# A change to a kernel

A Trainium2 kernel in raw Bass. Each change is traced through the code before it is run; then its result is given, and at the end why.

## The inputs

From the reference program:

~~~python
kernel_name = 'mk_seq_preln_d1_jaxref_r4_13ca23'
~~~

The reference program's inputs, by name, type and shape:

~~~text
L0_attn_x: float32 [8, 512, 256]
L0_attn_wq: float32 [256, 256]
L0_attn_wk: float32 [256, 256]
L0_attn_wv: float32 [256, 256]
L0_attn_wo: float32 [256, 256]
L0_attn_wg1: float32 [256, 128]
L0_attn_wg2: float32 [128, 256]
L0_attn_norm_w: float32 [256]
L0_ffn_centroids: float32 [8, 256]
L0_ffn_ln_g: float32 [8, 256]
L0_ffn_ln_b: float32 [8, 256]
L0_ffn_w1: float32 [8, 1024, 256]
L0_ffn_b1: float32 [8, 1024]
L0_ffn_w2: float32 [8, 256, 1024]
L0_ffn_b2: float32 [8, 256]
~~~

## The kernel

This version passes the check below. Parts that the changes do not touch are left out, as marked.

~~~python
from contextlib import ExitStack
from collections import namedtuple
import numpy as np
import concourse.bass as bass
from concourse import mybir
ALU = mybir.AluOpType
ACT = mybir.ActivationFunctionType
F32 = mybir.dt.float32
BF16 = mybir.dt.bfloat16
F32R = mybir.dt.float32r
I32 = mybir.dt.int32
U8 = mybir.dt.uint8
AX_X = mybir.AxisListType.X
P = 128
# ... lines 15 to 19 left out
def number(s):
    return s.half * s.of + s.par
def need(eng, sem, per, s, k):
    base = per * s.par + k + 1
    if not isinstance(s.half, int):
        eng.wait_ge(sem, s.half * (s.of * per) + base)
    elif s.of * per * s.half + base > 1:
        eng.wait_ge(sem, s.of * per * s.half + base)
# ... lines 28 to 30 left out
def build_program(nc, x, wq, wk, wv, wo, wg1, wg2, norm_w, centroids_t, ln_g, ln_b, w1_t, b1, w2_t, b2, out):
    NSEQ, T, D = x.shape
    G1 = wg1.shape[1]
    E = b2.shape[0]
    F = w1_t.shape[1] // (E * (D // P))
    TJ = T // P
    DC = D // P
    H = D // P
    NCH = H * TJ
    FC = F // P
# ... lines 41 to 45 left out
    MASKED = 5
# ... lines 47 to 51 left out
    EARLY = NSEQ - 3
    SLOTS = 4
    NA = 3 * SLOTS
    PAIRS = NCH // 2
    LAST = (TILES - 1) // SLOTS
    assert EARLY * T > E * (P - 1) + (NA - 1) * P
# ... lines 58 to 60 left out
    with ctx:
        def sb(name, shape, dt):
            return ctx.enter_context(nc.sbuf_tensor(name, shape, dt))
        def sem(name):
            return ctx.enter_context(nc.semaphore(name))
        w2_sb = sb("w2_sb", [P, E * FC * D], F32)
# ... lines 67 to 73 left out
            def take(self, n):
                self.at += n
                assert self.at <= self.end, (self.at, self.end)
                return arena[:, self.at - n:self.at]
# ... lines 78 to 81 left out
        x_sb = [lay.take(TJ * D) for _ in range(2)]
# ... lines 83 to 87 left out
        kq, decay, v_sb, gate, attn_t = ([None, None] for _ in range(5))
# ... lines 89 to 107 left out
        x_res = lay.take(TJ * D)
# ... lines 109 to 114 left out
        lay3 = Layout(0, dead_at)
        w1_now = [lay3.take(DC * F) for _ in range(SLOTS)]
        gathered = [lay3.take(RW + 2)[:, 0:RW] for _ in range(SLOTS)]
        h_sb = lay3.take(F)
        h_act = lay3.take(F)
# ... lines 120 to 130 left out
        rest_e = lay2.take(E)
        small = lay2.take(10 * E)
        ntile_i = lay2.take(2 * E).bitcast(I32)
        ge_f = lay2.take(TS * E)
        by_ge = lay2.take(TS * E)
# ... lines 136 to 148 stand in the diff
        b_col = sb("b_col", [P, E * DC], F32)
        b1_col = sb("b1_col", [P, E * FC], F32)
        aff = sb("aff", [P, TJ * E], F32)
        iota_e = sb("iota_e", [P, E], F32)
        iota_t = sb("iota_t", [P, TS], F32)
        iota_p = sb("iota_p", [P, 1], F32)
        minus_half = sb("minus_half", [P, 2 * TJ], F32)
        tile_expert = sb("tile_expert", [P, TS], I32)
# ... lines 157 to 167 left out
        bank_a = [ctx.enter_context(nc.psum_tensor(f"bank_a{i}", [P, 512], F32)) for i in range(2)]
# ... lines 169 to 172 left out
        s_xres = sem("xres_loaded")
        s_row_out = [sem(f"rows_stored{i}") for i in range(2)]
# ... lines 175 to 177 left out
        s_small = sem("small_loaded")
        s_w1 = [sem(f"w1_loaded{i}") for i in range(SLOTS)]
        s_w2 = sem("w2_loaded")
        s_b2 = sem("b2_loaded")
# ... lines 182 to 214 left out
        s_at0 = sem("attn_diag_set")
# ... lines 216 to 218 left out
        s_pick = sem("level_picked")
# ... lines 220 to 223 left out
        s_state = sem("state_ready")
        s_o = sem("o_done")
        s_og = sem("o_gated")
# ... lines 227 to 230 left out
        s_x1 = sem("x1_ready")
# ... lines 232 to 244 left out
        s_r = sem("tile_table_step")
        s_idx = sem("indices_ready")
        s_put = sem("put_ready")
        s_rows = [sem(f"rows_gathered{i}") for i in range(SLOTS)]
        s_zt = sem("z_transposed")
        s_xl = sem("xl_ready")
        s_h = sem("h_done")
        s_hb = sem("h_biased")
        s_hr = sem("h_ready")
# ... lines 254 to 256 left out
        s_out = [sem(f"rows_out{i}") for i in range(SLOTS)]
        s_mask = sem("mask_made")
        def tiles(buf, w=D):
            return buf.rearrange("p (j d) -> p j d", d=w)
# ... lines 261 to 271 left out
        def keys(buf, h=None):
            n = PAIRS if h is None else PAIRS // H
            return strided(buf, 0 if h is None else h * n * PAIR, [PAIR, n], [K_ODD - K_EVEN, 2], [1, P])
# ... lines 275 to 297 left out
        x_t = x.rearrange("b (j p) d -> b p j d", p=P)
        def seq_rows(ap, s):
            if isinstance(s.half, int):
                return ap[number(s)]
            return ap[bass.ds(number(s), 1)].squeeze(0)
        def need_apart(eng, sem, per, s, k):
            need(eng, sem, per, s, k)
            eng.sem_inc(s_held, 1)
        def column(buf, t):
            if isinstance(t.half, int):
                return buf[:, number(t):number(t) + 1]
            return buf[:, bass.ds(number(t), 1)]
# ... lines 310 to 313 left out
        def expert_of(t):
            if isinstance(t.half, int):
                return tile_expert[0:1, number(t):number(t) + 1]
            return tile_expert[0:1, bass.ds(number(t), 1)]
# ... lines 318 to 325 left out
        LAST_BUT_ONE, LAST_SEQ = Step(NSEQ // 2 - 1, 0, 2), Step(NSEQ // 2 - 1, 1, 2)
        def tile(n):
            return Step(n // SLOTS, n % SLOTS, SLOTS)
        def rounds(eng, turn):
            with eng.Fori(NA // SLOTS, LAST - 1) as r:
                for i in range(SLOTS):
                    turn(Step(r, i, SLOTS))
            for i in range((LAST - 1) * SLOTS, TILES):
                turn(Step(i // SLOTS, i % SLOTS, SLOTS))
        def exists(t):
            return not isinstance(t.half, int) or number(t) < TILES
        @block.sync
        def _(sp):
            sp.dma_start(tiles(x_sb[0]), x_t[0]).then_inc(s_x[0], 16)
            sp.dma_start(wk_sb.rearrange("p (c n) -> p c n", c=DC), wk.rearrange("(c p) n -> p c n", p=P)).then_inc(s_wqk, 16)
            sp.dma_start(wq_sb.rearrange("p (c n) -> p c n", c=DC), wq.rearrange("(c p) n -> p c n", p=P)).then_inc(s_wqk, 16)
            sp.dma_start(tiles(x_sb[1]), x_t[1]).then_inc(s_x[1], 16)
            sp.dma_start(wo_sb.rearrange("p (c n) -> p c n", c=DC), wo.rearrange("(c p) n -> p c n", p=P)).then_inc(s_wo_in, 16)
            sp.dma_start(norm_col[:, :], norm_w).then_inc(s_wo_in, 16)
            sp.dma_start(cent_sb[:, :], centroids_t).then_inc(s_small, 16)
            sp.dma_start(g_col[:, :], ln_g).then_inc(s_small, 16)
            sp.dma_start(b_col[:, :], ln_b).then_inc(s_small, 16)
            sp.dma_start(b1_col[:, :], b1).then_inc(s_small, 16)
            for e in range(E):
                w = slice(e * FC * D, (e + 1) * FC * D)
                sp.dma_start(w2_sb[:, w], w2_t[:, w]).then_inc(s_w2, 16)
            def step(a, b, c, nxt):
                ahead = before(nxt, -1) if nxt is not None else None
# ... lines 354 to 362 stand in the diff
                    need(sp, s_state, 5, c, 5)
                    need(sp, s_dz, H, b, H)
# ... lines 365 to 370 stand in the diff
                    sp.wait_ge(s_idx, 1 if number(t) < NA else 3)
                e = sp.value_load(expert_of(t), min_val=0, max_val=E - 1)
# ... lines 373 to 379 stand in the diff
        @block.gpsimd
        def _(pool):
            start_at_one(pool, [*s_ve.values(), *s_neg.values(), *s_rstd.values(), *s_shift.values(), s_sloti, s_tree, s_qk, s_q0, s_bscale])
            made = 0
            def own(ins):
                nonlocal made
# ... lines 386 to 400 left out
            pool.memset(skip[:, 0:NA], 0)
# ... lines 402 to 423 left out
            def norm(n, s):
                need_apart(pool, s_mom[n], TJ, s, TJ)
                pool.tensor_scalar(neg_mean[n][:, :], mom[n][:, :, 0], -1.0, None, ALU.mult).then_inc(s_neg[n], 1)
                pool.tensor_scalar(var_eps[n][:, :], mom[n][:, :, 1], EPS, None, ALU.add).then_inc(s_ve[n], 1)
# ... lines 428 to 432 left out
            def double_norm(s):
                need_apart(pool, s_mom["u"], TJ, s, TJ)
                pool.tensor_scalar(neg_mean["u"][:, :], mom["u"][:, :, 0], -1.0, None, ALU.mult).then_inc(s_neg["u"], 1)
                pool.tensor_scalar(var_eps["u"][:, 0:TJ], mom["u"][:, :, 1], EPS, None, ALU.add).then_inc(s_ve["u"], 1)
                pool.tensor_scalar(var_eps["u"][:, TJ:2 * TJ], mom["u"][:, :, 1], 1.0 + EPS, EPS * EPS, ALU.mult,
                                   ALU.add).then_inc(s_ve["u"], 1)
# ... lines 439 to 442 left out
                pool.tensor_tensor(shift["u"][:, :].rearrange("p (two j) -> p two j", two=2),
                                   neg_mean["u"][:, :].unsqueeze(1).broadcast_to([P, 2, TJ]),
                                   rstd["u"][:, :].rearrange("p (two j) -> p two j", two=2), ALU.mult).then_inc(s_shift["u"], 1)
                pool.tensor_scalar(base_scale[:, :], rstd["u"][:, 0:TJ], 1.0, None, ALU.add).then_inc(s_bscale, 1)
            def scatter_rows(c):
                n = number(c)
                need(pool, s_slot, 2, c, 2)
                pool.tensor_copy(slot_i[:, n * TJ:(n + 1) * TJ], slot_f[:, n * TJ:(n + 1) * TJ]).then_inc(s_sloti, 1)
                need_apart(pool, s_sloti, 1, c, 1)
                need_apart(pool, s_zn, TJ, c, TJ)
                need_apart(pool, s_base, TJ, c, TJ)
                need_apart(pool, s_alpha, 1, c, 1)
                for j in range(TJ):
                    t = n * TJ + j
# ... lines 457 to 473 stand in the diff
                    need(pool, s_f0, H, a, H)
                    need(pool, s_state, 5, before(a, 2), 5)
                    for l in range(1, LEVELS + 1):
                        if l > 1:
# ... lines 478 to 484 left out
                if c is not None:
# ... lines 486 to 489 left out
                if a is None:
                    need(pool, s_on, TJ, b, 0)
                    norm("o", b)
                if nxt is not None:
                    need(pool, s_xn, TJ, nxt, 0)
                    norm("x", nxt)
                if a is not None:
                    need(pool, s_o, 2, before(a, 2), 2)
                    pool.tensor_tensor(queries(kq[a.par]), q_raw.rearrange("p (m s) -> p m s", s=2 * P),
                                       tree(dec, 0).rearrange("p (m s) -> p m s", s=2 * P), ALU.mult).then_inc(s_q0, 1)
            def gather(n):
                p = n % SLOTS
                need(pool, s_yo, 1, Step(n // SLOTS - 1, p, SLOTS), 1)
                pool.indirect_dma_start(out=gathered[p].bitcast(I32), out_offset=None, in_=rows,
                                        in_offset=bass.IndirectOffsetOnAxis(ap=take_idx[:, n:n + 1], axis=0)).then_inc(s_rows[p], 16)
            def target(n):
                p = n % SLOTS
                pool.wait_ge(s_rows[p], 16 * (n // SLOTS) + 16)
                pool.tensor_scalar(put_of[:, n:n + 1], gathered[p][:, 2 * D + 1:2 * D + 2], skip[:, n:n + 1], None, ALU.add).then_inc(s_put, 1)
            def scatter(n):
                p = n % SLOTS
                pool.wait_ge(s_put, n + 1)
                need(pool, s_yo, 1, Step(n // SLOTS, p, SLOTS), 1)
                pool.indirect_dma_start(out=out, out_offset=bass.IndirectOffsetOnAxis(ap=put_of[:, n:n + 1], axis=0),
                                        in_=y_out[p], in_offset=None, bounds_check=N - 1, oob_is_err=False).then_inc(s_out[p], 16)
            def turn(n):
                target(n)
                if n + SLOTS < TILES:
                    pool.wait_ge(s_put, n + 1)
                    gather(n + SLOTS)
                scatter(n)
            norm("x", Step(0, 0, 2))
# ... lines 522 to 532 stand in the diff
            for n in range(NA - SLOTS, TILES):
                turn(n)
            for p in range(SLOTS):
                pool.wait_ge(s_out[p], 16 * ((TILES - p + SLOTS - 1) // SLOTS))
        @block.scalar
        def _(act):
            start_at_one(act, [s_wide, s_mix, s_xn, s_f, s_on, s_xnt, s_k, s_qs, s_g1, s_v, s_gate, s_kt, s_ont, s_x1t, s_alpha, s_zn, s_base, s_xl, s_hr])
# ... lines 540 to 552 left out
            def wide_pick(b, l):
                h = 2 ** l
                need(act, s_lev, H * LEVELS, b, H * l + H)
                if l == MASKED:
                    need(act, s_at0, H, b, H)
# ... lines 558 to 562 left out
            def normed(n, dst, src, s, j, done):
                act.activation(dst, tiles(src)[:, j], ACT.Identity, bias=shift[n][:, j:j + 1],
                               scale=rstd[n][:, j:j + 1]).then_inc(done, 1)
            def x_norm(a):
                need(act, s_shift["x"], 1, a, 1)
                need(act, s_tp, DC, a, 0)
                for j in range(TJ):
                    normed("x", tiles(xn)[:, j], x_sb[a.par], a, j, s_xn)
            def xn_copy(a, i):
# ... lines 572 to 574 left out
                copy(xn_t[:, i * T:(i + 1) * T], bank_a[i][:, :]).then_inc(s_xnt, 1)
            def k_sigmoid(a, h):
# ... lines 577 to 579 left out
                act.activation(keys(kq[a.par], h), split_chunks(bank_a[h][:, :]), ACT.Sigmoid).then_inc(s_k, 1)
# ... lines 581 to 586 left out
            def q_sigmoid(a, h):
# ... lines 588 to 591 left out
                act.activation(q_raw[:, h * T:(h + 1) * T], bank_a[h][:, :], ACT.Sigmoid).then_inc(s_qs, 1)
            def o_norm(c, j):
                need(act, s_shift["o"], 1, c, 1)
                normed("o", tiles(o_sb)[:, j], o_sb, c, j, s_on)
# ... lines 596 to 600 left out
            def g1_copy(a):
                need(act, s_g1z, 1, a, 1)
                copy(g1_t, bank_a[0][:, :]).then_inc(s_g1, 1)
# ... lines 604 to 613 left out
            def v_copy(a, i):
                if i == 0:
                    need(act, s_o, 2, before(a, 2), 2)
                need(act, s_vz, 2, a, i + 1)
                copy(v_sb[a.par][:, i * 512:(i + 1) * 512], bank_a[1 - i][:, :]).then_inc(s_v, 1)
            def gate_sigmoid(a, i):
                if i == 0:
                    need(act, s_og, 2, before(a, 2), 2)
                need(act, s_gz, 2, a, i + 1)
                act.activation(gate[a.par][:, i * 512:(i + 1) * 512], bank_a[1 - i][:, :], ACT.Sigmoid).then_inc(s_gate, 1)
            def alphas(c):
                need(act, s_best, 1, c, 1)
                act.activation(tiles(row_sb, RW)[:, :, 2 * D], aff_best[:, :], ACT.Sigmoid)
                n = number(c)
                copy(tiles(row_sb, RW)[:, :, 2 * D + 1], ids[:, n * TJ:(n + 1) * TJ]).then_inc(s_alpha, 1)
            def rows_of(c):
                need(act, s_shift["u"], 1, c, 1)
                need(act, s_bscale, 1, c, 1)
                n = number(c)
                if n > 0:
                    act.wait_ge(s_row_out[n > EARLY], 16 * TJ * (n - EARLY if n > EARLY else n))
                for j in range(TJ):
                    act.activation(tiles(row_sb, RW)[:, j, 0:D], tiles(x1)[:, j], ACT.Identity,
                                   bias=shift["u"][:, TJ + j:TJ + j + 1],
                                   scale=rstd["u"][:, TJ + j:TJ + j + 1]).then_inc(s_zn, 1)
                    act.activation(tiles(row_sb, RW)[:, j, D:2 * D], tiles(x1)[:, j], ACT.Identity,
                                   bias=shift["u"][:, j:j + 1], scale=base_scale[:, j:j + 1]).then_inc(s_base, 1)
            def step(a, b, c, nxt):
                def of(s, f, *args):
                    if s is not None:
# ... lines 644 to 651 left out
                if b is not None:
# ... lines 653 to 655 left out
                if b is not None:
# ... lines 657 to 659 left out
                of(a, k_sigmoid, 1)
                of(a, one_minus_k, 0)
                of(b, mix, 4, 0)
                of(a, q_sigmoid, 0)
                of(c, o_copy, 0)
# ... lines 665 to 670 stand in the diff
                of(b, wide_pick, 5)
                of(a, q_sigmoid, 1)
                of(b, wide_pick, 6)
                of(b, k_tok_copies)
                of(a, g1_copy)
                of(a, v_copy, 0)
                of(a, v_copy, 1)
# ... lines 678 to 683 stand in the diff
                of(c, rows_of)
                of(c, alphas)
            def gains(t):
                if isinstance(t.half, int):
                    act.wait_ge(s_idx, 1 if number(t) < NA else 3)
                e = act.value_load(expert_of(t), min_val=0, max_val=E - 1)
                need(act, s_zt, 1, t, 1)
                need(act, s_h, 2, before(t, 2), 2)
                for i in range(DC):
                    act.activation(xl_t[t.par % 2][:, i * P:(i + 1) * P], bank_b[0][:, i * P:(i + 1) * P], ACT.Identity,
                                   bias=b_col[:, bass.ds(e * DC + i, 1)], scale=g_col[:, bass.ds(e * DC + i, 1)]).then_inc(s_xl, 1)
            def relu(t):
                need(act, s_ye, 1, t, 0)
                for i in range(2):
                    need(act, s_hb, 2, t, i + 1)
                    w = slice(i * F // 2, (i + 1) * F // 2)
                    act.activation(h_act[:, w], h_sb[:, w], ACT.Relu).then_inc(s_hr, 1)
            def turn(t):
                relu(t)
                if exists(before(t, -2)):
# ... lines 704 to 727 stand in the diff
        def _(pe):
            start_at_one(pe, [s_tp, s_kz, s_qz, s_g1z, s_vz, s_gz, s_dz, s_lev, s_k7, s_kv, s_o, s_ot, s_y, s_t2, s_affz, s_rank, s_zt, s_h, s_ye])
            def level(b, l, h):
                buf = kq[b.par]
                if l == 0:
                    need(pe, s_q0, 1, b, 1)
                need(pe, s_mix, 2 * H * LEVELS, b, 2 * (H * l + h + 1))
                if l <= MASKED + 1:
                    need(pe, s_pick, 2 * MASKED, b, 2 * max(l - 1, 0))
# ... lines 737 to 740 left out
            def transposes(a, i):
                need(pe, s_xn, TJ, a, TJ)
                need(pe, s_at0, H, a, 0)
                for j in range(TJ):
                    m = pe.transpose(bank_a[i][:, j * P:(j + 1) * P], tiles(xn)[:, j, i * P:(i + 1) * P], ident[:, :])
# ... lines 746 to 749 left out
            def k_proj(a, h, i):
                need(pe, s_xnt, DC, a, max(h, i) + 1)
                m = channels(wk_sb, D, h, bank_a[h], i)
                if i == DC - 1:
                    m.then_inc(s_kz, 1)
            def q_proj(a, h, i):
                need(pe, s_k, H, a, h + 1)
                m = channels(wq_sb, D, h, bank_a[h], i)
                if i == DC - 1:
                    m.then_inc(s_qz, 1)
            def g1_proj(a, i):
                need(pe, s_q, H, a, 1)
                m = channels(wg1_sb, G1, 0, bank_a[0], i)
                if i == DC - 1:
                    m.then_inc(s_g1z, 1)
            def v_proj(a, half):
# ... lines 766 to 769 left out
                for j in range(2):
                    for i in range(DC):
                        t0 = i * T + (2 * half + j) * P
                        m = pe.matmul(bank_a[1 - half][:, j * D:(j + 1) * D], xn_t[:, t0:t0 + P], wv_sb[:, i * D:(i + 1) * D],
                                      start=(i == 0), stop=(i == DC - 1))
                m.then_inc(s_vz, 1)
            def gate_proj(a, half):
                need(pe, s_g1, 1, a, 1)
                need(pe, s_v, 2, a, half + 1)
                for j in range(2):
                    t0 = (2 * half + j) * P
                    m = pe.matmul(bank_a[1 - half][:, j * D:(j + 1) * D], g1_t[:, t0:t0 + P], wg2_sb[:, :], start=True, stop=True)
                m.then_inc(s_gz, 1)
            def diagonal(a, h):
                need(pe, s_qk, 1, a, 1)
                need(pe, s_gate, 2, a, h + 1)
                pe.matmul(bank_a[1 - h][:, :], ones[:, :], qk[:, h * T:(h + 1) * T], start=True, stop=True).then_inc(s_dz, 1)
            def k_transposes(b):
                need(pe, s_up, 2 * H * LEVELS, b, 2 * H * LEVELS)
                need(pe, s_og, 2, b, 0)
# ... lines 790 to 807 left out
            def outputs(b, half, between=None):
                need(pe, s_pick, 2 * MASKED, b, 2 * MASKED)
                need(pe, s_wide, 6, b, 6)
                need(pe, s_state, 5, b, 5)
                for c in (2 * half, 2 * half + 1):
                    for h in range(H):
# ... lines 814 to 820 left out
                        if (c % 2, h) == (1, H - 1):
                            m.then_inc(s_o, 1)
                        if between is not None:
                            between(2 * (c * H + h))
                            between(2 * (c * H + h) + 1)
            def o_transposes(c, i):
                if i == 0:
                    need(pe, s_aff, 1, c, 0)
                else:
                    need(pe, s_x1t, DC, c, 0)
                    need(pe, s_slot, 2, c, 0)
                for j in range(TJ):
                    need(pe, s_on, TJ, c, TJ if i else j + 1)
                    m = pe.transpose(bank_c[i][:, j * P:(j + 1) * P], tiles(o_sb)[:, j, i * P:(i + 1) * P], ident[:, :])
                m.then_inc(s_ot, 1)
# ... lines 836 to 843 left out
            def x1_transposes(c):
                need(pe, s_x1, 2, c, 2)
                for i in range(DC):
                    for j in range(TJ):
                        m = pe.transpose(bank_c[i][:, j * P:(j + 1) * P], tiles(x1)[:, j, i * P:(i + 1) * P], ident[:, :])
# ... lines 849 to 857 left out
            def ranks(c):
                need(pe, s_route, 6, c, 6)
                need(pe, s_x1t, DC, c, DC)
                if number(c) in (EARLY - 1, NSEQ - 1):
                    pe.matmul(bank_c[1][:, E * TJ:E * (TJ + 1)], ones[:, :], upto5[:, :, TJ], start=True, stop=True).then_inc(s_total, 1)
                pe.matmul(bank_c[1][:, 0:E * TJ], earlier, hot5[:, :, 1:TJ + 1], start=True, stop=False)
                pe.matmul(bank_c[1][:, 0:E * TJ], ones[:, :], upto5[:, :, 0:TJ], start=False, stop=True).then_inc(s_rank, 1)
            def step(a, b, c, nxt):
                def of(s, f, *args):
                    if s is not None:
                        f(s, *args)
                if b is not None and isinstance(b.half, int) and number(b) == 0:
                    pe.wait_ge(s_wo, DC)
                    pe.wait_ge(s_small, 64)
# ... lines 872 to 874 left out
                if c is not None and isinstance(c.half, int) and number(c) == 0:
# ... lines 876 to 880 left out
                if c is not None and number(c) > 0:
                    ranks(before(c, 1))
                of(a, k_proj, 0, 0)
                of(b, level, 1, 0)
# ... lines 885 to 890 stand in the diff
                of(a, q_proj, 0, 0)
                of(b, level, 3, 0)
                of(a, q_proj, 0, 1)
# ... lines 894 to 899 stand in the diff
                of(c, out_proj, 0, 0)
                of(b, level, 5, 0)
                of(c, out_proj, 0, 1)
                of(b, level, 5, 1)
                of(c, out_proj, 1, 0)
                of(b, level, 6, 0)
# ... lines 906 to 911 stand in the diff
                of(b, k_transposes)
                of(a, g1_proj, 1)
                of(b, key_values)
                of(a, v_proj, 0)
                of(a, v_proj, 1)
                of(a, gate_proj, 0)
                if a is None:
# ... lines 919 to 925 left out
                if b is not None:
                    outputs(b, 0, None if c is None else lambda n: affinity(c, n))
                of(a, diagonal, 1)
                of(b, outputs, 1)
            def z_transposes(t):
                p = t.par
                pe.wait_ge(s_rows[p], t.half * 16 + 16)
                need(pe, s_xl, DC, t, 0)
# ... lines 934 to 943 stand in the diff
                        m = pe.matmul(bank_a[k // 4][:, k % 4 * P:(k % 4 + 1) * P], w1_now[t.par][:, i * F + k * P:i * F + (k + 1) * P],
                                      xl_t[t.par % 2][:, i * P:(i + 1) * P], start=(i == 0), stop=(i == DC - 1))
                    if k % 4 == 3:
                        m.then_inc(s_h, 1)
            def down(t):
                p = t.par % 2
                if isinstance(t.half, int):
                    pe.wait_ge(s_idx, 1 if number(t) < NA else 3)
                e = pe.value_load(expert_of(t), min_val=0, max_val=E - 1)
                need(pe, s_yb, 1, before(t, 2), 1)
                for k in range(FC):
                    if k % 4 == 0:
                        need(pe, s_hr, 2, t, k // 4 + 1)
                    m = pe.matmul(bank_l[p][:, 0:D], h_act[:, k * P:(k + 1) * P], w2_sb[:, bass.ds(e * (FC * D) + k * D, D)],
                                  start=(k == 0), stop=(k == FC - 1))
                m.then_inc(s_ye, 1)
            def turn(t):
                if exists(before(t, -1)):
                    up(before(t, -1))
                if exists(before(t, -2)):
                    z_transposes(before(t, -2))
                down(t)
            pe.wait_ge(s_const, 1)
# ... lines 967 to 995 stand in the diff
        def _(dve):
            start_at_one(dve, [*s_stat.values(), *s_mom.values(), s_f0, s_q, s_up, s_pick, s_state, s_og,
                               s_x1, s_at0, s_aff, s_best, s_route, s_slot, s_hb, s_yb, s_yo])
            def sums(n, src, js):
                for j in js:
                    dve.bn_stats(stat[n][:, j, :], tiles(src)[:, j]).then_inc(s_stat[n], 1)
            def moments(n, s):
                need(dve, s_shift[n], 1, s, 0)
                for j in range(TJ):
                    need_apart(dve, s_stat[n], TJ, s, j + 1)
# ... lines 1006 to 1021 left out
            def pick(b, l):
                if l == 0:
                    need_apart(dve, s_at0, H, b, H)
                else:
                    need_apart(dve, s_pick, 2 * MASKED, b, 2 * l)
                for odd in range(2):
# ... lines 1028 to 1030 left out
                    dve.copy_predicated(picked(attn_t[b.par], l, odd), mask, scores.rearrange("p m (n h) -> p m n h", h=2 ** l)).then_inc(s_pick, 1)
            def attn_diagonal(a, h):
                need(dve, s_o, 2, before(a, 2), 2)
                need(dve, s_dz, H, a, h + 1)
                dve.tensor_tensor(attn_t[a.par][:, h * T:(h + 1) * T].rearrange("p (n t) -> p n t", t=P),
                                  bank_a[1 - h][:, :].rearrange("p (n t) -> p n t", t=P),
                                  ident[:, :].unsqueeze(1).broadcast_to([P, TJ, P]), ALU.mult).then_inc(s_at0, 1)
            def affinities(c):
                need(dve, s_rstd["u"], 1, c, 1)
                need(dve, s_affz, 1, c, 1)
                dve.tensor_tensor(by_e(aff[:, :]), by_e(bank_c[0][:, 0:TJ * E]),
                                  rstd["u"][:, 0:TJ].unsqueeze(2).broadcast_to([P, TJ, E]), ALU.mult).then_inc(s_aff, 1)
# ... lines 1043 to 1045 left out
            def route(c):
                def over_e(ap):
                    return ap.unsqueeze(2).broadcast_to([P, TJ, E])
                def over_j(ap):
                    return ap.unsqueeze(1).broadcast_to([P, TJ, E])
# ... lines 1051 to 1053 left out
                dve.scalar_tensor_tensor(out=by_e(is_max), in0=by_e(is_max), scalar=-float(E), in1=over_j(iota_e[:, :]),
                                         op0=ALU.mult, op1=ALU.add).then_inc(s_route, 1)
# ... lines 1056 to 1061 left out
                dve.scalar_tensor_tensor(out=hot5[:, :, 1:TJ + 1].rearrange("p e j -> p j e"), in0=over_j(iota_e[:, :]),
                                         scalar=-float(E), in1=over_e(first), op0=ALU.add, op1=ALU.is_equal).then_inc(s_route, 1)
                need(dve, s_route, 6, c, 5)
                dve.tensor_tensor_scan(out=upto, data0=carry, data1=hot, initial=0.0, op0=ALU.mult, op1=ALU.add).then_inc(s_route, 1)
# ... lines 1066 to 1084 left out
            def tile_experts(t0, n):
# ... lines 1086 to 1090 left out
                dve.tensor_copy(tile_expert[:, t0:t0 + n], picked_e).then_inc(s_idx, 1)
# ... lines 1092 to 1101 left out
            def early_tables():
                tile_counts(region_e, 0)
                tile_experts(0, NA)
                tile_rows(region_e, NA)
                dve.tensor_scalar(take_idx[:, 0:NA], column_of(4, NA), row_at[:, 1:2], None, ALU.add).then_inc(s_idx, 1)
                own(dve.tensor_scalar(t_upto, t_upto, float(NA), None, ALU.min))
                own(dve.tensor_tensor(rest_e[:, 1:E], t_upto[:, 1:E], t_upto[:, 0:E - 1], ALU.subtract))
                own(dve.tensor_copy(rest_e[:, 0:1], t_upto[:, 0:1]))
                own(dve.scalar_tensor_tensor(out=rest_e, in0=rest_e, scalar=float(P), in1=region_e, op0=ALU.mult, op1=ALU.add))
            def last_tables(part):
                n = TS - NA
                number_1, sum_last, row, last_row, beyond = (column_of(i, n) for i in (0, 3, 4, 5, 6))
                if part == 0:
                    tile_counts(rest_e, P - 1)
                    tile_experts(NA, n)
                elif part == 1:
                    tile_rows(rest_e, n)
                    own(dve.tensor_scalar(row, row, row_at[:, 1:2], None, ALU.add))
                else:
                    own(dve.tensor_tensor(d_last[:, 0:E - 1], end_e[:, 1:E], end_e[:, 0:E - 1], ALU.subtract))
                    own(dve.tensor_scalar(last_e[:, 0:1], end_e[:, 0:1], -1.0, None, ALU.add))
                    own(dve.tensor_tensor(table(by_ge, n), table(ge_f, n), over_tiles(d_last[:, 0:E - 1], n), ALU.mult))
                    own(dve.tensor_reduce(sum_last, table(by_ge, n), AX_X, ALU.add))
                    own(dve.tensor_scalar(last_row, sum_last, last_e[:, 0:1], None, ALU.add))
                    dve.tensor_tensor(take_idx[:, NA:TS], row, last_row, ALU.min).then_inc(s_idx, 1)
                    own(dve.scalar_tensor_tensor(out=beyond, in0=iota_t[:, 0:n], scalar=1.0, in1=number_1, op0=ALU.add, op1=ALU.subtract))
                    own(dve.scalar_tensor_tensor(out=row, in0=beyond, scalar=float(P), in1=row, op0=ALU.mult, op1=ALU.add))
                    own(dve.tensor_tensor(row, row, last_row, ALU.is_gt))
                    dve.tensor_scalar(skip[:, NA:TS], row, float(SKIP), None, ALU.mult).then_inc(s_idx, 1)
            def slots(c):
                n = number(c)
                need(dve, s_rank, 1, c, 1)
                if n in (EARLY - 1, NSEQ - 1):
# ... lines 1135 to 1139 left out
                dve.tensor_reduce(slot_f[:, n * TJ:(n + 1) * TJ], by_e(place), AX_X, ALU.add).then_inc(s_slot, 1)
            def centre():
                dve.wait_ge(s_csum, 1)
                cent = cent_sb[:, :].rearrange("p (c e) -> p c e", e=E)
                dve.scalar_tensor_tensor(out=cent, in0=bank_c[0][:, 0:E].unsqueeze(1).broadcast_to([P, DC, E]), scalar=-1.0 / D,
                                         in1=cent, op0=ALU.mult, op1=ALU.add).then_inc(s_cent, 1)
# ... lines 1146 to 1150 left out
            def q_mult(a, h):
                need(dve, s_qs, H, a, h + 1)
                dve.tensor_tensor(q_raw[:, h * T:(h + 1) * T], bank_a[h][:, :], q_raw[:, h * T:(h + 1) * T],
                                  ALU.mult).then_inc(s_q, 1)
            def residual(c, half):
                need(dve, s_y, 2, c, half + 1)
                if half == 0:
                    dve.wait_ge(s_xres, number(c) * 16 + 16)
# ... lines 1159 to 1162 left out
                dve.tensor_tensor(x1[:, w], bank_c[half][:, :], x_res[:, w], ALU.add).then_inc(s_x1, 1)
            def states(b):
                need(dve, s_kv, 2, b, 1)
                f7 = tree(decay[b.par], LEVELS)
                dve.tensor_copy(state[:, 0:D], bank_b[0][:, 0:D]).then_inc(s_state, 1)
                for c in range(1, TJ - 1):
                    for h in range(H):
                        n = c * H + h
                        if h == 0:
                            need(dve, s_state, 5, b, 2 * c - 1)
                        if n == 4:
                            need(dve, s_kv, 2, b, 2)
                        dve.scalar_tensor_tensor(out=state[:, n * P:(n + 1) * P], in0=state[:, (n - H) * P:(n - H + 1) * P],
                                                 scalar=f7[:, h * TJ + c:h * TJ + c + 1],
                                                 in1=bank_b[n // 4][:, n % 4 * P:(n % 4 + 1) * P],
                                                 op0=ALU.mult, op1=ALU.add).then_inc(s_state, 1)
            def gating(b, i):
                if i == 0:
                    need(dve, s_gate, 2, b, 2)
                    need(dve, s_ot, DC, b, 0)
                need(dve, s_o, 2, b, i + 1)
# ... lines 1184 to 1189 stand in the diff
                        f(s, *args)
                def output(b, affinities_of=None, diagonal_of=None):
                    of(diagonal_of, attn_diagonal, 0)
                    of(b, gating, 0)
                    if b is not None:
                        need(dve, s_og, 2, b, 1)
# ... lines 1196 to 1199 left out
                def level(l):
                    of(b, update, l, 0)
                    if 0 < l <= MASKED:
# ... lines 1203 to 1205 left out
                if c is not None and b is not None:
                    need(dve, s_og, 2, c, 2)
# ... lines 1208 to 1210 left out
                if c is not None and number(c) > 0:
# ... lines 1212 to 1220 left out
                if c is not None:
                    for half in range(2):
                        residual(c, half)
                        if a is None:
                            need(dve, s_x1, 2, c, half + 1)
                            sums("u", x1, (2 * half, 2 * half + 1))
                of(a, q_mult, 1)
                if c is not None:
                    if a is not None:
                        need(dve, s_x1, 2, c, 2)
                        sums("u", x1, range(TJ))
# ... lines 1232 to 1237 stand in the diff
                    sums("o", o_sb, (2, 3))
                    moments("o", b)
                    return
                of(b, states)
                of(nxt, x_stats)
                if nxt is None:
                    early_tables()
                if b is not None and c is None:
# ... lines 1246 to 1248 left out
                if b is None:
                    dve.wait_ge(s_mask, 1)
                    dve.tensor_copy(masks[:, :].rearrange("p (l m s) -> p l m s", m=PAIRS, s=HALF),
                                    mask_f.rearrange("p (l s) -> p l s", s=HALF).unsqueeze(2).broadcast_to([P, 2 * LEVELS, PAIRS, HALF])).then_inc(s_mask, 1)
                    dve.wait_ge(s_mask, 2)
            x_stats(Step(0, 0, 2))
            dve.wait_ge(s_wo_in, 32)
            for i in range(DC):
# ... lines 1257 to 1272 stand in the diff
                need(dve, s_ye, 1, t, 1)
                need(dve, s_yo, 1, t, 0)
                dve.tensor_tensor(y_sb, bank_l[p % 2][:, 0:D], b2_sb[:, bass.ds(e * D, D)], ALU.add).then_inc(s_yb, 1)
                need(dve, s_yb, 1, t, 1)
                if not isinstance(t.half, int) or t.half > 0:
                    dve.wait_ge(s_out[p], t.half * 16)
                dve.scalar_tensor_tensor(out=y_out[p], in0=y_sb, scalar=gathered[p][:, 2 * D:2 * D + 1],
                                         in1=gathered[p][:, D:2 * D], op0=ALU.mult, op1=ALU.add).then_inc(s_yo, 1)
            def turn(t):
                one = before(t, -1) if exists(before(t, -1)) else None
                if one is not None:
                    bias_h(one, 0)
                if not isinstance(t.half, int) or number(t) > 0:
                    finish(before(t, 1))
                if one is not None:
# ... lines 1288 to 1312 stand in the diff
def kernel(**inputs):
    import concourse.bacc as bacc
    from concourse.bass_utils import run_bass_kernel_spmd
    def columns(a):
# ... lines 1317 to 1322 left out
    E, F, D = g["ffn_w1"].shape
    arrays = {
# ... lines 1325 to 1331 left out
        "b2": g["ffn_b2"],
# ... lines 1333 to 1341 left out
~~~

## The check

Each version is built for the chip and then run in the instruction-level simulator with its race detector on. The run must end, and the outputs must be finite and agree with the reference within bounds. A version can fail by a data race, a semaphore race, a deadlock, NaN or inf, wrong values, a read of memory that it has not written, or a refusal by the build. The simulator fills memory that was never written with NaN and refuses most reads of bytes that still belong to an earlier tile.

## Change 1, to the kernel above

~~~diff
--- before.py
+++ after.py
@@ -136,13 +136,13 @@
         per_tile = lay2.take(7 * TS)
         k_mix = [sb(f"k_mix{i}", [P, PAIRS * P], F32)[:, :] for i in range(2)]
         b2_sb = lay3.take(E * D)
+        xl_t = [lay3.take(DC * P) for _ in range(2)]
         ident = sb("ident", [P, P], F32)
         ones = sb("ones", [P, P], F32)
         masks = sb("masks", [P, LEVELS * NCH * HALF], U8)
         y_out = [k_mix[i // 2][:, i % 2 * D:(i % 2 + 1) * D] for i in range(SLOTS)]
         over_masks = masks[:, :].bitcast(F32)
-        xl_t = [over_masks[:, i * DC * P:(i + 1) * DC * P] for i in range(2)]
-        y_sb = over_masks[:, 2 * DC * P:2 * DC * P + D]
+        y_sb = over_masks[:, 0:D]
         norm_col = sb("norm_col", [P, DC], F32)
         cent_sb = sb("cent_sb", [P, DC * E], F32)
         g_col = sb("g_col", [P, E * DC], F32)
@@ -354,9 +354,6 @@
                 if ahead is not None and number(ahead) < NSEQ:
                     need_apart(sp, s_xn, TJ, a, TJ)
                     sp.dma_start(tiles(x_sb[ahead.par]), seq_rows(x_t, ahead)).then_inc(s_x[ahead.par], 16)
-                if b is not None:
-                    need_apart(sp, s_x1, 2, b, 0)
-                    sp.dma_start(tiles(x_res), seq_rows(x_t, b)).then_inc(s_xres, 16)
                 if a is None:
                     need(sp, s_o, 2, c, 2)
                     need(sp, s_og, 2, c, 2)
@@ -365,6 +362,10 @@
                     need(sp, s_q0, 1, b, 1)
                     for n in range(SLOTS):
                         fetch_w1(tile(n))
+                    sp.dma_start(b2_sb, b2.rearrange("e f -> (e f)").partition_broadcast(P)).then_inc(s_b2, 16)
+                if b is not None:
+                    need_apart(sp, s_x1, 2, b, 0)
+                    sp.dma_start(tiles(x_res), seq_rows(x_t, b)).then_inc(s_xres, 16)
             def fetch_w1(t):
                 p = t.par
                 if isinstance(t.half, int):
@@ -373,7 +374,6 @@
                 need(sp, s_h, 2, before(t, SLOTS), 2)
                 sp.dma_start(w1_now[p], w1_t[:, bass.ds(e * (DC * F), DC * F)]).then_inc(s_w1[p], 16)
             pipeline(sp, step)
-            sp.dma_start(b2_sb, b2.rearrange("e f -> (e f)").partition_broadcast(P)).then_inc(s_b2, 16)
             for n in range(SLOTS, NA):
                 fetch_w1(tile(n))
             rounds(sp, fetch_w1)
@@ -457,17 +457,21 @@
                     pool.indirect_dma_start(out=rows, out_offset=bass.IndirectOffsetOnAxis(ap=slot_i[:, t:t + 1], axis=0),
                                             in_=tiles(row_sb, RW)[:, j].bitcast(I32), in_offset=None).then_inc(s_row_out[n >= EARLY], 16)
             def step(a, b, c, nxt):
+                if a is None:
+                    pool.wait_ge(s_idx, 2)
+                    need(pool, s_o, 2, c, 2)
+                    need(pool, s_og, 2, c, 2)
+                    need(pool, s_state, 5, c, 5)
+                    pool.wait_ge(s_row_out[0], 16 * TJ * EARLY)
+                    for n in range(2):
+                        gather(n)
                 if c is not None and b is not None:
                     need(pool, s_on, TJ, c, 0)
                     norm("o", c)
                 if c is not None and number(c) > 0:
                     scatter_rows(before(c, 1))
                 if a is None:
-                    pool.wait_ge(s_idx, 2)
-                    need(pool, s_o, 2, c, 2)
-                    need(pool, s_state, 5, c, 5)
-                    pool.wait_ge(s_row_out[0], 16 * TJ * EARLY)
-                    for n in range(SLOTS):
+                    for n in range(2, SLOTS):
                         gather(n)
                 if a is not None:
                     dec = decay[a.par]
@@ -522,11 +526,12 @@
             make_masks()
             pipeline(pool, step)
             scatter_rows(LAST_BUT_ONE)
+            turn(0)
             double_norm(LAST_SEQ)
-            for n in range(4):
+            for n in range(1, 5):
                 turn(n)
             scatter_rows(LAST_SEQ)
-            for n in range(4, NA - SLOTS):
+            for n in range(5, NA - SLOTS):
                 turn(n)
             pool.wait_ge(s_row_out[1], 16 * TJ * (NSEQ - EARLY))
             pool.wait_ge(s_idx, 5)
@@ -665,6 +670,9 @@
                 of(b, mix, 4, 1)
                 of(c, o_copy, 1)
                 of(a, one_minus_k, 1)
+                if a is None:
+                    act.wait_ge(s_small, 64)
+                    gains(tile(0))
                 for l in (5, 6):
                     for h in range(H):
                         of(b, mix, l, h)
@@ -678,6 +686,8 @@
                 of(a, gate_sigmoid, 0)
                 of(c, x1_copies)
                 of(a, gate_sigmoid, 1)
+                if a is None:
+                    relu(tile(0))
                 of(nxt, x_norm)
                 of(a, mix, 0, 0)
                 of(a, mix, 0, 1)
@@ -704,24 +714,21 @@
                     gains(before(t, -2))
             x_norm(Step(0, 0, 2))
             pipeline(act, step)
-            act.wait_ge(s_small, 64)
-            need(act, s_pick, 2 * MASKED, LAST_SEQ, 2 * MASKED)
-            gains(tile(0))
             gains(tile(1))
             for j in range(TJ):
                 o_norm(LAST_SEQ, j)
-            relu(tile(0))
+            gains(tile(2))
+            relu(tile(1))
             for i in range(DC):
                 o_copy(LAST_SEQ, i)
-            gains(tile(2))
-            turn(tile(1))
-            relu(tile(2))
+            gains(tile(3))
+            turn(tile(2))
             x1_copies(LAST_SEQ)
-            gains(tile(4))
+            turn(tile(3))
             rows_of(LAST_SEQ)
-            turn(tile(3))
+            turn(tile(4))
             alphas(LAST_SEQ)
-            for n in range(4, NA):
+            for n in range(5, NA):
                 turn(tile(n))
             rounds(act, turn)
         @block.tensor
@@ -885,6 +892,9 @@
                 of(a, k_proj, 0, 1)
                 of(b, level, 1, 1)
                 of(a, k_proj, 1, 0)
+                if a is None:
+                    need(pe, s_og, 2, c, 2)
+                    z_transposes(tile(0))
                 of(b, level, 2, 0)
                 of(a, k_proj, 1, 1)
                 of(b, level, 2, 1)
@@ -894,6 +904,9 @@
                 of(b, level, 3, 1)
                 of(c, o_transposes, 0)
                 of(c, o_transposes, 1)
+                if a is None:
+                    need(pe, s_at0, H, b, H)
+                    up(tile(0), range(FC // 2))
                 of(b, level, 4, 0)
                 of(a, q_proj, 1, 0)
                 of(b, level, 4, 1)
@@ -906,6 +919,8 @@
                 of(c, out_proj, 1, 1)
                 of(b, level, 6, 1)
                 of(a, q_proj, 1, 1)
+                if a is None:
+                    up(tile(0), range(FC // 2, FC))
                 if b is None:
                     pe.wait_ge(s_wvg, 48)
                 of(a, g1_proj, 0)
@@ -934,10 +949,10 @@
                 for i in range(DC):
                     m = pe.transpose(bank_b[0][:, i * P:(i + 1) * P], gathered[p][:, i * P:(i + 1) * P], ident[:, :])
                 m.then_inc(s_zt, 1)
-            def up(t):
+            def up(t, ks=range(FC)):
                 need(pe, s_xl, DC, t, DC)
                 pe.wait_ge(s_w1[t.par], t.half * 16 + 16)
-                for k in range(FC):
+                for k in ks:
                     if k % 4 == 0:
                         need(pe, s_hb, 2, before(t, 1), k // 4 + 1)
                     for i in range(DC):
@@ -967,29 +982,29 @@
             pe.wait_ge(s_wqk, 32)
             pipeline(pe, step)
             c = LAST_SEQ
-            need(pe, s_og, 2, c, 2)
-            z_transposes(tile(0))
+            need(pe, s_og, 2, c, 1)
             z_transposes(tile(1))
-            ranks(LAST_BUT_ONE)
-            need(pe, s_at0, H, c, H)
-            up(tile(0))
-            o_transposes(c, 0)
-            o_transposes(c, 1)
             pe.wait_ge(s_w2, 16 * E)
             need(pe, s_pick, 2 * MASKED, c, 2 * MASKED)
             need(pe, s_wide, 6, c, 6)
-            turn(tile(0))
+            down(tile(0))
+            ranks(LAST_BUT_ONE)
+            up(tile(1))
+            z_transposes(tile(2))
+            o_transposes(c, 0)
+            o_transposes(c, 1)
+            turn(tile(1))
             for half in range(2):
                 for j in range(2):
                     out_proj(c, half, j)
-            turn(tile(1))
+            turn(tile(2))
             x1_transposes(c)
-            turn(tile(2))
+            turn(tile(3))
             for n in range(DC * TJ):
                 affinity(c, n)
-            turn(tile(3))
+            turn(tile(4))
             ranks(c)
-            for n in range(4, NA):
+            for n in range(5, NA):
                 turn(tile(n))
             rounds(pe, turn)
         @block.vector
@@ -1184,6 +1199,16 @@
                 w = slice(i * 512, i * 512 + 512)
                 dve.scalar_tensor_tensor(out=o_sb[:, w], in0=bank_b[i][:, :], scalar=QSCALE, in1=gate[b.par][:, w],
                                          op0=ALU.mult, op1=ALU.mult).then_inc(s_og, 1)
+            def bias_h(t, n):
+                if isinstance(t.half, int) and n == 0:
+                    dve.wait_ge(s_idx, 1 if number(t) < NA else 3)
+                e = dve.value_load(expert_of(t), min_val=0, max_val=E - 1)
+                need(dve, s_hr, 2, t, 0)
+                need(dve, s_h, 2, t, n + 1)
+                b = b1_col[:, bass.ds(e * FC + n * FC // 2, FC // 2)]
+                dve.tensor_tensor(h_sb[:, n * 512:(n + 1) * 512].rearrange("p (k t) -> p k t", t=P),
+                                  bank_a[n][:, :].rearrange("p (k t) -> p k t", t=P),
+                                  b.unsqueeze(2).broadcast_to([P, FC // 2, P]), ALU.add).then_inc(s_hb, 1)
             def step(a, b, c, nxt):
                 def of(s, f, *args):
                     if s is not None:
@@ -1232,6 +1257,8 @@
                     moments("u", c)
                 if a is None:
                     states(b)
+                    for n in range(2):
+                        bias_h(tile(0), n)
                     output(b, c)
                     route(c)
                     need(dve, s_og, 2, b, 2)
@@ -1257,16 +1284,6 @@
                 dve.tensor_scalar(wo_sb[:, i * D:(i + 1) * D], wo_sb[:, i * D:(i + 1) * D], norm_col[:, i:i + 1], None,
                                   ALU.mult).then_inc(s_wo, 1)
             pipeline(dve, step)
-            def bias_h(t, n):
-                if isinstance(t.half, int) and n == 0:
-                    dve.wait_ge(s_idx, 1 if number(t) < NA else 3)
-                e = dve.value_load(expert_of(t), min_val=0, max_val=E - 1)
-                need(dve, s_hr, 2, t, 0)
-                need(dve, s_h, 2, t, n + 1)
-                b = b1_col[:, bass.ds(e * FC + n * FC // 2, FC // 2)]
-                dve.tensor_tensor(h_sb[:, n * 512:(n + 1) * 512].rearrange("p (k t) -> p k t", t=P),
-                                  bank_a[n][:, :].rearrange("p (k t) -> p k t", t=P),
-                                  b.unsqueeze(2).broadcast_to([P, FC // 2, P]), ALU.add).then_inc(s_hb, 1)
             def finish(t):
                 p = t.par
                 e = dve.value_load(expert_of(t), min_val=0, max_val=E - 1)
@@ -1288,25 +1305,28 @@
                     bias_h(one, 1)
             c = LAST_SEQ
             slots(LAST_BUT_ONE)
+            bias_h(tile(1), 0)
+            dve.wait_ge(s_b2, 16)
+            need(dve, s_pick, 2 * MASKED, c, 2 * MASKED)
+            finish(tile(0))
+            bias_h(tile(1), 1)
             for n in range(2):
-                bias_h(tile(0), n)
-            turn(tile(0))
+                bias_h(tile(2), n)
             for half in range(2):
                 residual(c, half)
                 need(dve, s_x1, 2, c, half + 1)
                 sums("u", x1, (2 * half, 2 * half + 1))
             moments("u", c)
-            dve.wait_ge(s_b2, 16)
-            turn(tile(1))
             turn(tile(2))
+            turn(tile(3))
             affinities(c)
             route(c)
-            turn(tile(3))
+            turn(tile(4))
             slots(c)
             for part in range(3):
-                turn(tile(4 + part))
+                turn(tile(5 + part))
                 last_tables(part)
-            for n in range(7, NA):
+            for n in range(8, NA):
                 turn(tile(n))
             rounds(dve, turn)
             finish(tile(TILES - 1))
~~~

### Trace

1. Hunks in order.
- Allocation: `xl_t` moves from `over_masks` to `lay3` (2·DC·P floats); `y_sb` becomes `over_masks[:, 0:D]`.
- sp `step`: the `x_res` load moves below the `fetch_w1` calls; the `b2_sb` load (s_b2) joins the `a is None` block.
- pool `step`: gathers 0 and 1 move to the top with a new s_og wait; 2 and 3 stay lower.
- pool tail: `turn(0)` precedes `double_norm`; the ranges shift.
- act: `gains(tile(0))` and `relu(tile(0))` enter the last step; the tail shifts.
- PE: `z_transposes(tile(0))` (bank_b[0]) and two halves of `up(tile(0))` (bank_a) enter the last step; `up` gets `ks`; the tail reorders.
- DVE: `bias_h` moves above `step` and runs for tile 0 after `states(b)`; the tail reorders.

2. Sizes and names. Banks hold 512 floats and a half of `h_sb` is 512, so TJ=4, FC=8; DC=2, H=2. `xl_t` takes 512 floats of `lay3`; `take` asserts its end, but `dead_at` is left out, so no total can be formed. `gains`, `relu`, `z_transposes`, `up`, `gather` and `fetch_w1` are all defined before their engine's `pipeline(...)` call, and `bias_h` is moved above it. All names resolve. `xl_t` sits in the same arena as `w1_now` and `h_act`, already matmul operands.

3. Is the last step entered once? The `a is None` code uses both `b` and `c`, so it is step(None, LAST_SEQ, LAST_BUT_ONE, None): c has parity 0, b parity 1.

4. Can pool block at its new top? `pool.wait_ge(s_idx, 2)` is met by `early_tables`, run by DVE one step before (`nxt is None`). s_o, s_og and s_state of c come from that step's outputs, gating and states. `16 * TJ * EARLY` counts scatters of sequences 0..EARLY-1; the step with c = EARLY scatters EARLY-1, and that is the previous step. No wait needs this step's norm("o", c). Closed for progress.

5. Are gathers 0 and 1 early for their memory? Formerly norm("o", c) stood ahead and implied s_og through the moments; the explicit `need(pool, s_og, 2, c, 2)` replaces that. `scatter_rows(before(c, 1))`, with its wait on pool's own s_sloti, also stood ahead; pool's previous-step read of `q_raw` (s_q0) was older than that. Nothing printed places `q_raw` inside `gathered[0]` or `gathered[1]`: the layout lines are left out. This remains a small open risk.

6. sp: `fetch_w1` used to follow the x_res wait on x1 of c. What did that wait protect? Residual reads `x_res` and bank_c, and `x_res` is needed again for LAST_SEQ, so it cannot be dead arena. The waits for s_o, s_og, s_state of c and s_dz, s_q0 of b remain before the fetch and before b2. In steps with `a` the block is skipped, so order is unchanged. x_res for LAST_SEQ still waits s_x1 of c; `residual` waits s_xres.

7. bank_b[0] in the last step. Write: `z_transposes(tile(0))` after `need(pe, s_og, 2, c, 2)`, so gating of c has read both banks. Read: gains(0) after s_zt. The next visible bank_b contents are read by `states(b)` after `key_values(b)`; before that PE runs `up(tile(0), ...)`, which waits `need(pe, s_xl, DC, t, DC)`. Gains has therefore finished reading before k_transposes and key_values are issued.

8. bank_a. `need(pe, s_at0, H, b, H)` puts attn_diagonal's reads before up(0). Projections into bank_a are `of(a, ...)`, none here. First half fills k=0..3 in bank_a[0], second k=4..7 in bank_a[1], each raising s_h at k%4==3. The s_hb need has half=-1, par=3: -8+6+(1 or 2)+1 = 0 or 1, not above 1, so skipped. bias_h(0,n) waits s_h n+1 and reads bank_a[n]; up(1) waits s_hb of tile 0 per bank. Closed.

9. Cycle in the last step? Act reaches gains(0) after mix 4 and o_copy(c,1). o_copy needs o_transposes(c,1), which PE issues before up(0). gains(0) needs z(0), earlier on PE. Mix 4 prepares level 4, which follows up(0) on PE. So up's s_xl wait can be met. DVE bias_h(0) follows states(b), which needs key_values, behind both up halves. Act relu(0) follows k_tok_copies and x1_copies, so key_values and affinity do not wait on relu. No cycle.

10. `xl_t` lifetime. gains(0) no longer waits s_pick, because xl_t left the masks. Its chain is s_zt, s_rows[0], pool's waits for c; PE had issued diagonal(b) earlier and completes matmuls in order. `h_sb` and `h_act` follow s_h, so also s_w1 and sp's full waits. `b1_col` and `b_col` are covered by act's `s_small` wait, reaching DVE through s_xl and s_h.

11. `y_sb` on masks 0:D. finish(0) waits s_pick of LAST_SEQ and s_ye; PE waited s_pick and s_wide before `down(tile(0))`. Mask readers of the last sequence are done. finish(0) also has `dve.wait_ge(s_b2, 16)` ahead.

12. `need(pe, s_og, 2, c, 1)` was 2. z(1) touches bank_b[0] only; gating(b,0) reads bank_b[0] and is the first increment. The Trainium skill separates collisions by bank, so bank_b[1] being read at that time is harmless. z(1) also waits s_xl of tile 0.

13. Tail, first trips.
- PE: z(1), down(0), ranks(LBO), up(1), z(2), o_transposes, turn(1) = up(2), z(3), down(1).
- Act: gains(1), o_norm, gains(2), relu(1), o_copy, gains(3), turn(2) = relu(2), gains(4).
- DVE: slots, bias(1,0), finish(0), bias(1,1), bias(2,0..1), residual, moments, turn(2) = bias(3,0), finish(1), bias(3,1).

slots needs ranks, after down(0), whose relu(0) is in the pipeline. relu(1) needs s_ye≥2, down(0). up(2) needs gains(2) and bias(1); bias(2) needs relu(1). out_proj needs o_copy. All point backward. bias(1,0) needs s_hr≥3: initial 1 plus relu(0)'s two.

14. Gathers ahead. z(4) in PE turn(2) needs gather(4), in pool turn(0), after finish(0); that is why turn(0) precedes double_norm. Were double_norm first, it needs moments only, so neither order loops. z(5) in turn(3) needs gather(5), pool turn(1), finish(1) in DVE turn(2): available. z(6) needs finish(2), in DVE turn(3): available.

15. Middle: pool turn(4) gathers 8 after finish(4), in DVE turn(5), beyond slots(LAST). slots needs ranks(c) after PE turn(4); down(4) needs act's relu(4), after rows_of, whose shift comes from double_norm, already past. rows_of's wait is 16·TJ·2 on s_row_out[1]: EARLY and LAST_BUT_ONE, both scattered. Then scatter_rows(LAST) needs s_slot and alphas, both reachable. z(9) in PE turn(7) needs gather(9), after that scatter, and finish(5) in DVE turn(6): reachable.

16. Last: NA=12. DVE needs tile 12 at turn(11), act at turn(10); `last_tables` ends after turn(7), raising s_idx to 5. Pool runs 5..7, then waits s_idx 5, then 8 onward. finish covers 0, then n-1 for each turn(n), then TILES-1: each once.

17. Weighing. Each moved access keeps a printed wait, and no wait cycle or miscounted semaphore appears. The riskiest new access is z(0)/gains(0) in bank_b[0] amid the last sequence's work; `need(pe, s_og, 2, c, 2)` and the s_xl wait in `up` close it. What remains is the unseen arena layout (step 5) and its size. The forecast is that it passes.

Verdict before the run: it passes the check (chance of passing: 74 in 100).

### Result

The version failed with a data race.

~~~text
RaceCondition: Single-core race (core 0)
READ(tile_expert) without proper synchronization with prior op WRITE(tile_expert) which is DVE instruction #757, but this READ is only synchronized with DVE instructions through #748.
Prior Instruction I-9702 : DVE TensorCopy wait:S[tile_table_step]>=30 out=[dt.int32@tile_expert_set+12:[[40, 128], [1, 28]]] in=[dt.float32@arena_set+31412:[[33808, 128], [1, 28]]]  update:S[indices_ready]++1
Current Instruction I-317 :  SP TensorLoad out=[R[SP_tmp_load_tile_expert_310]] in=[dt.int32@tile_expert_set:R[SP_tmp_315][[40, 1], [1, 1]], dt.int32@tile_expert_set:R[SP_tpb_base_hi][[40, 1], [1, 1]]] 
~~~

## Trying a fix

The message has SP's register-indexed load of `tile_expert` racing with DVE #757, the copy of 28 entries from entry 12, `tile_experts(NA, n)`; SP is synchronized only through #748. In the `Fori` loop of `rounds(sp, fetch_w1)` a tile's `half` is no integer, so `fetch_w1` skips its `s_idx` wait and loads the expert before its own `s_h` wait. At tile 12 the newest wait is tile 11's, for `up` of tile 7. That needs `bias_h` of tile 6, in DVE `turn(5)`. Formerly `last_tables(0)` preceded `turn(5)`; the loop's change to `turn(tile(5 + part))` puts it after. SP must therefore wait for the third `s_idx` increment before its loop. Act, PE and DVE need no such mend: act and DVE wait for 3 at tile 12 with an integer half, and PE passes `s_hb` of tile 12 before `down` of it.

~~~diff
--- before.py
+++ after.py
@@ -377,4 +377,5 @@
             for n in range(SLOTS, NA):
                 fetch_w1(tile(n))
+            sp.wait_ge(s_idx, 3)
             rounds(sp, fetch_w1)
         @block.gpsimd
~~~

The wait places every looped SP load after `tile_experts(NA, n)`. Increments 4 and 5 come later from DVE, ordered after the three counted, so they do not race with it. DVE reaches `last_tables(0)` after `turn(5)`, which needs weights only through tile 6, already requested, so no cycle arises. The remaining risk is a second fault in the later rounds or in left-out layout lines, which the stopped run had not reached. Chance of passing: 88 in 100.

The patched version passed the check.

The pass confirms that `sp.wait_ge(s_idx, 3)` before `rounds(sp, fetch_w1)` cures the fault; the patched version was not run on a chip. It runs once, ahead of the loop, and leaves the change whole. What it gives up is that SP's load for tile 12 can no longer run ahead of the late table, which that load needs anyway. The passing run reported no second fault.

## Why change 1 failed

The deciding rule is in the code: `fetch_w1` waits on `s_idx` only under `if isinstance(t.half, int)`, so inside the `Fori` loop its load of the expert number is ordered only by what earlier waits imply. Before the change, DVE's own program order, `last_tables(0)` ahead of `turn(tile(5))`, carried the table write into that implied chain.

A chip could be harmed: the Trainium skill's architecture page calls unsynchronised concurrent access a real hazard, and SP could take a stale expert number and fetch the wrong `w1`.

The trace in hindsight. Step 16 is where it was missed. It says "DVE needs tile 12 at turn(11), act at turn(10)" and never asks when SP needs it, though SP fetches `SLOTS` tiles ahead and loads the expert before its `s_h` wait.

Two unchanged pieces of the code show it: `sp.wait_ge(s_idx, 1 if number(t) < NA else 3)` stands under `isinstance(t.half, int)`, and `rounds` passes `Step(r, i, SLOTS)`. Comparing `turn(tile(4 + part))` with `turn(tile(5 + part))` then shows which `bias_h` the write has slipped behind.

Step 6 checked SP's arena waits but not this read. Step 17's "Each moved access keeps a printed wait" is false: the moved write's SP reader had only an indirect order, and the move broke it. The recounted semaphore values in steps 8, 13 and 15 hold.

To carry over. When a table write shifts by a turn in a software pipeline, find each engine's first read of the new columns, the prefetching queue included, and recount the wait chain wherever an explicit wait is skipped for register-valued loop steps.
